# A change to a kernel

A Trainium2 kernel in raw Bass. Each change is traced through the code before it is run; then its result is given, and at the end why.

## The inputs

From the reference program:

~~~python
kernel_name = 'mk_gnn_preln_d4_gnn_r8_7b6047'
~~~

The reference program's inputs, by name, type and shape:

~~~text
x: float32 [6250, 128]
src: int32 [200000]
dst: int32 [200000]
edge_attr_20: float32 [200000, 20]
edge_type_64: int32 [200000]
edge_weight1: float32 [200000, 1]
L0_gnn_W1: float32 [128, 128]
L0_gnn_b1: float32 [128]
L0_gnn_W2: float32 [128, 128]
L0_gnn_b2: float32 [128]
L1_gnn_W_in: float32 [128, 128]
L1_gnn_W_f1: float32 [20, 128]
L1_gnn_b_f1: float32 [128]
L1_gnn_W_f2: float32 [128, 128]
L1_gnn_b_f2: float32 [128]
L1_gnn_W_o1: float32 [128, 128]
L1_gnn_b_o1: float32 [128]
L1_gnn_W_o2: float32 [128, 128]
L1_gnn_b_o2: float32 [128]
L2_gnn_Wl: float32 [128, 128]
L2_gnn_bl: float32 [128]
L2_gnn_Wr: float32 [128, 128]
L2_gnn_br: float32 [128]
L2_gnn_We: float32 [1, 128]
L2_gnn_att: float32 [128]
L2_gnn_bias_out: float32 [128]
L2_gnn_bn_gamma: float32 [128]
L2_gnn_bn_beta: float32 [128]
L3_gnn_rel_embed_weight: float32 [64, 128]
L3_gnn_W: float32 [128, 128]
~~~

## The kernel

This version passes the check below. Parts that the changes do not touch are left out, as marked.

~~~python
from contextlib import ExitStack
import concourse.bass as bass
from concourse import mybir
F32 = mybir.dt.float32
BF16 = mybir.dt.bfloat16
I32 = mybir.dt.int32
ALU = mybir.AluOpType
ACT = mybir.ActivationFunctionType
AX = mybir.AxisListType.X
P = 128
NODES = 6250
D = 128
EDGES = 200000
# ... lines 14 to 16 left out
WIN = (NODES + P - 1) // P
WP = WIN + 1
LAST = NODES - (WIN - 1) * P
KG = 4
GE = KG * P
U = 4
NG = (EDGES // GE + 1 + WIN + U - 1) // U * U
# ... lines 24 to 29 left out
RW = 4
C_WT, C_SRC, C_DST, C_TYPE = 0, 1, 2, 3
TURNS = NG // (2 * U)
MW = 132
M_SRC, M_DST, M_TYPE = 128, 129, 130
NOWHERE = WP * P
BIG = 2.0 ** 100
LOW = -(2.0 ** 90)
FAR = float(1 << 22)
NL = NG + 5 * U
# ... lines 40 to 42 left out
COLS, COL_DST, COL_HIDE, COL_REL, COL_KIND = 16, 0, 4, 8, 12
NS = NG + 4 * U
GP = NL // KG
class Since:
    def __init__(self):
        self.counts = {}
    def __call__(self, sem):
        return self.counts.get(sem.name, 0)
    def cleared(self, sems):
        for sem in sems:
            self.counts[sem.name] = 0
    def passed(self, n, *sems):
        for sem in sems:
            self.counts[sem.name] = self(sem) + n
def program(nc, x, src, dst, attr, etype, weight, W1, b1, W2, b2, W_in, W_f1, b_f1, W_f2, b_f2,
            W_o1, b_o1, W_o2, b_o2, Wl, bl, Wr, br, We, att, bias_out, bn_g, bn_b, rel, WT3, out):
    since = Since()
    top = ExitStack()
    def sb(stack, name, shape, dt=F32):
        return stack.enter_context(nc.sbuf_tensor(name, shape, dt))
    def pb(stack, name, shape, dt=F32):
        return stack.enter_context(nc.psum_tensor(name, shape, dt))
    def sem(name, stack=top):
        return stack.enter_context(nc.semaphore(name))
    def dram(name, shape, dt=F32):
        return nc.dram_tensor(name, shape, dt, kind="Internal").ap()
    with top:
        erec = dram("edge_records", [2 * EP, RW])
        eattr = dram("edge_attributes", [2 * EP, RBF])
        esrc = dram("edge_sources", [2 * EP, 1], I32)
        epos = dram("edge_positions", [2 * EP, 1], I32)
        tpos = dram("target_positions", [EP, 1], I32)
# ... lines 75 to 77 left out
        lists = dram("group_lists", [2, 2, NL], I32)
        bases = dram("group_bases", [2, NL])
        skeys = dram("source_keys", [NS, 2 * GE], BF16)
        scols = dram("source_columns", [NS * P, COLS])
        iota_b = sb(top, "iota_b", [P, P], BF16)
        iota_i = sb(top, "iota_i", [P, P], I32)
        iota_f, half_less = sb(top, "iota_f", [P, P]), sb(top, "half_less", [P, WP + 1])
        ident = sb(top, "ident", [P, P])
        ident_b = sb(top, "ident_b", [P, P], BF16)
        apart_b = sb(top, "apart_b", [P, P], BF16)
        before = sb(top, "before", [P, P])
        ones = sb(top, "ones", [P, P])
        ones_b = sb(top, "ones_b", [P, P], BF16)
        glist = [sb(top, f"glist{o}", [1, 2, NL], I32) for o in range(2)]
# ... lines 92 to 99 left out
        rows = {}
        for name, b in dict(b1=b1, b2=b2, b_o1=b_o1, b_o2=b_o2, bl=bl, br=br).items():
            rows[name] = sb(top, "row_" + name, [1, D]), b
# ... lines 103 to 108 left out
        part_id, part_i = sb(top, "part_id", [P, 2]), sb(top, "part_i", [P, 1], I32)
# ... lines 110 to 112 left out
        loaded, made, cast, chain, stored = (sem(n) for n in ("loaded", "made", "cast", "chain", "stored"))
# ... lines 114 to 118 left out
        n_loads = len(weights) + len(rows) + len(wide) + 4
        with nc.Block() as block:
            @block.sync
            def _(sp):
                for t, w in weights.values():
                    sp.dma_start(t[:, :], w).then_inc(loaded, 16)
                for t, b in rows.values():
# ... lines 126 to 131 left out
                for half in range(2):
                    sp.dma_start(rel_f[half * NTYPE:(half + 1) * NTYPE, :], rel).then_inc(loaded, 16)
                sp.wait_ge(loaded, 16 * n_loads)
            @block.gpsimd
            def _(pool):
                pool.iota(iota_i[:, :], pattern=[[1, P]], base=0, channel_multiplier=0).then_inc(made, 1)
                pool.iota(part_i[:, :], pattern=[[0, 1]], base=0, channel_multiplier=1).then_inc(made, 1)
                pool.memset(ident[:, :], 0.0).then_inc(made, 1)
                pool.memset(before[:, :], 1.0).then_inc(made, 1)
                pool.wait_ge(made, 4)
                pool.affine_select(out=ident[:, :], in_=ident[:, :], compare_op=ALU.not_equal, fill=1.0,
# ... lines 143 to 146 left out
            def _(dve):
# ... lines 148 to 151 left out
                nc.vector.tensor_copy(ident_b[:, :], ident[:, :]).then_inc(cast, 1)
                nc.vector.tensor_scalar(apart_b[:, :], ident[:, :], BIG, -BIG, ALU.mult, ALU.add).then_inc(cast, 1)
# ... lines 154 to 164 left out
        k.nc, k.since, k.link, k.chain, k.linked, k.sem, k.sb, k.pb = nc, since, link, chain, linked, sem, sb, pb
        k.x, k.out = x, out
        k.src, k.dst, k.attr, k.etype, k.weight = src, dst, attr, etype, weight
        k.erec, k.eattr, k.esrc, k.epos, k.tpos, k.mrec, k.table3, k.table, k.lists, k.bases, k.skeys, k.scols = erec, eattr, esrc, epos, tpos, mrec, table3, table, lists, bases, skeys, scols
        k.iota_b, k.iota_f, k.half_less, k.ident, k.ident_b, k.apart_b = iota_b, iota_f, half_less, ident, ident_b, apart_b
        k.before, k.ones, k.ones_b, k.glist, k.gbase = before, ones, ones_b, glist, gbase
        k.gsame, k.gfresh = gsame, gfresh
        k.weights, k.rows, k.wide, k.w_f1, k.bf1, k.rel2, k.part_id = weights, rows, wide, w_f1, bf1, rel2, part_id
        k.banks = pb(top, "banks", [P, 8, 512])
        k.psum = [k.banks[:, i, :] for i in range(8)]
        k.staging, k.staging_t = staging, staging_t
        k.src_win = k.staging[:, :].bitcast(BF16)[:, 0:J]
        k.src_id, k.src_base = k.staging_t[:, 0:NG], k.staging_t[:, NG:2 * NG]
        k.attr_copied = sem("attr_copied")
# ... lines 179 to 182 left out
        k.near = sb(top, "near", [P, WP, 3 * D], BF16)
        k.stat = [sb(top, f"stat{i}", [P, WIN]) for i in range(2)]
        k.top, k.stored, k.begun, k.loading = top, stored, sem("begun"), sem("loading")
        k.stage = {n: sem(n) for n in (
            "staged", "turned", "turned_sb", "multiplied", "epilogued", "bulk_act", "bulk_pe",
            "rel_ready", "onehot_ready", "onehot_turned", "onehotT_ready", "summed", "added",
            "attr_turned", "attrT_ready", "hidden_ready", "size_ready", "exps_ready", "logs_ready", "positive_ready",
            "soft_ready", "off_ready",
            "filter_ready", "far_ready", "biased", "message_ready", "index_ready",
            "edge_term", "near_ready", "in1", "in2", "in3", "edge_dot", "scores", "spread", "group_max", "kinds_ready", "kept",
# ... lines 193 to 199 stand in the diff
        layernorm_relu(k)
        publish(k, k.hs, True)
        segment_sums(k, 0)
        node_product(k, "W1", "b1", k.hs, k.hs, "relu", add=k.acc)
        node_product(k, "W2", "b2", k.hs, k.xs, "add")
        layernorm_relu(k)
        node_product(k, "W_in", None, k.hs, k.hs, "copy")
# ... lines 207 to 215 left out
        with nc.sbuf_tensor("right", [P, WIN, D], F32) as right:
# ... lines 217 to 240 left out
def pack_edges(k):
    nc, link, sem, sb = k.nc, k.link, k.sem, k.sb
    pads = (WIN * P, NOWHERE, 0)
    with ExitStack() as own:
        ends = [sb(own, n, [P, J], I32) for n in ("e_src", "e_dst", "e_type")]
        e_wt = sb(own, "e_wt", [P, J])
        win_i = sb(own, "win_i", [P, J], I32)
# ... lines 248 to 256 left out
        mixed, mixed_i = sb(own, "mixed", [P, 1]), sb(own, "mixed_i", [P, 1], I32)
        cleared, packed, rec_out, windowed, signed, counted = (
            sem(n) for n in ("cleared", "packed", "rec_out", "windowed", "signed", "counted"))
        end_in = [sem(f"end_in{i}") for i in range(4)]
        turned_up, found = sem("turned_up"), sem("found")
# ... lines 262 to 266 left out
        with nc.Block() as block:
# ... lines 268 to 284 left out
            def _(pool):
                ri = rec[:, :, :].bitcast(I32)
# ... lines 287 to 299 left out
            def _(pe):
                pe.wait_ge(windowed, 1)
                nc.tensor.matmul(k.psum[0][0:P - 1, 0:1], k.ident_b[:, 1:P], win[0][:, 0:1], start=True, stop=True)\
                    .then_inc(turned_up, 1)
                pe.wait_ge(found, 1)
                nc.tensor.matmul(k.psum[1][:, 0:2], k.ones[:, :], dropped[:, :], start=True, stop=True).then_inc(turned_up, 1)
                for o in range(2):
                    pe.wait_ge(counted, o + 1)
                    nc.tensor.matmul(k.psum[2 + o][:, 0:WP], k.ones[:, :], own_count[o][:, :], start=True, stop=True)\
                        .then_inc(turned_up, 1)
            @block.vector
            def _(dve):
# ... lines 312 to 324 left out
                link(dve, nc.vector.tensor_tensor(dropped[0:P - 1, 1:2], win[0][0:P - 1, J - 1:J], k.psum[0][0:P - 1, 0:1],
                                                  ALU.is_gt))
                dve.sem_inc(found, 1)
                for w in range(WP):
                    link(dve, nc.vector.tensor_scalar(seen[0][:, :], win[0][:, :], float(w), None, ALU.is_equal, ALU.add,
                                                      accum_out=own_count[0][:, w:w + 1]))
                dve.sem_inc(counted, 1)
                dve.wait_ge(turned_up, 2)
                link(dve, nc.vector.tensor_reduce(mixed[:, :], k.psum[1][:, 0:2], AX, ALU.max))
# ... lines 334 to 338 left out
                for o in range(2):
                    dve.wait_ge(turned_up, 3 + o)
                    link(dve, nc.vector.tensor_copy(count[o][:, :], k.psum[2 + o][:, 0:WP]))
        a = [sb(own, f"scan{i}", [P, WP]) for i in range(2)]
        groups, groups_i = sb(own, "groups", [P, WP]), sb(own, "groups_i", [P, WP], I32)
        gi_i, gi = sb(own, "gi_i", [GP, KG], I32), sb(own, "gi", [GP, KG])
# ... lines 345 to 347 left out
        gw_i, gs_i = [sb(own, f"gwi{o}", [GP, KG], I32) for o in range(2)], [sb(own, f"gsi{o}", [GP, KG], I32) for o in range(2)]
        gb = [sb(own, f"gb{o}", [GP, KG]) for o in range(2)]
        numbered, listed, list_out, list_in = sem("numbered"), sem("listed"), sem("list_out"), sem("list_in")
# ... lines 351 to 359 left out
        with nc.Block() as block:
# ... lines 361 to 364 left out
            def _(dve):
                dve.wait_ge(numbered, 1)
                link(dve, nc.vector.tensor_copy(gi[:, :], gi_i[:, :]))
                for o in range(2):
                    ends_at = scan(dve, count[o], WP)
                    link(dve, nc.vector.tensor_tensor(first[o][:, :], ends_at[:, 0:WP], count[o][:, :], ALU.subtract))
                    link(dve, nc.vector.tensor_scalar(groups_i[:, :], count[o][:, :], float(GE - 1), None, ALU.add))
# ... lines 372 to 378 left out
                    link(dve, nc.vector.scalar_tensor_tensor(groups[:, 0:WIN], groups[:, 0:WIN], -float(GE),
# ... lines 380 to 383 left out
                    link(dve, nc.vector.scalar_tensor_tensor(gs[o][:, :], gi[:, :], float(GE), gs[o][:, :], ALU.mult, ALU.add))
                    link(dve, nc.vector.tensor_scalar(gs[o][:, :], gs[o][:, :], float(EDGES), None, ALU.min))
                    if o == 0:
                        link(dve, nc.vector.scalar_tensor_tensor(gs[o][:, :], mixed[0:GP, :].to_broadcast([GP, KG]), float(EP),
# ... lines 388 to 390 left out
                    nc.vector.tensor_scalar(gb[o][:, :], gw[o][:, :], float(P), None, ALU.mult).then_inc(listed, 1)
                dve.wait_ge(list_in, 64)
                for o in range(2):
# ... lines 394 to 396 left out
                    link(dve, nc.vector.tensor_scalar(k.gfresh[o][:, :], same[:, :], -BIG, BIG, ALU.mult, ALU.add))
# ... lines 398 to 410 left out
        pos_i = sb(own, "pos_i", [P, J], I32)
# ... lines 412 to 414 left out
        part, part_to = sb(own, "part", [P, T, RW]), sb(own, "part_to", [P, T], I32)
        part_src, part_attr = sb(own, "part_src", [P, T, 1], I32), sb(own, "part_attr", [P, T, RBF])
        pads_out, part_in, part_out, part_free, scattering = (
            sem(n) for n in ("pads_out", "part_in", "part_out", "part_free", "scattering"))
        ranked, pos_ready, pos_out, moved, src_back = (sem(n) for n in ("ranked", "pos_ready", "pos_out", "moved", "src_back"))
        earlier, attr_out = sem("earlier"), sem("attr_out")
# ... lines 421 to 423 left out
        with nc.Block() as block:
            @block.tensor
            def _(pe):
                nc.tensor.matmul(k.psum[0][:, 0:WP], k.before[:, :], own_count[0][:, :], start=True, stop=True).then_inc(earlier, 1)
            @block.vector
            def _(dve):
# ... lines 430 to 432 left out
                with if_mixed(dve):
                    nc.vector.tensor_scalar(pos[:, :], win[0][:, :], float(WIN), FAR, ALU.is_ge, ALU.mult).then_inc(ranked, 1)
                    for w in range(WP):
                        dve.wait_ge(ranked, 1 + 4 * w)
                        nc.vector.tensor_scalar(seen[0][:, :], win[0][:, :], float(w), None, ALU.is_equal).then_inc(ranked, 1)
# ... lines 438 to 477 left out
            def _(pool):
                with if_mixed(pool):
                    pool.sem_inc(part_free, 1)
                    with pool.Fori(0, NCH, 1) as c:
                        pool.wait_ge(part_in, c * PART + PART)
                        pool.sem_inc(scattering, 1)
# ... lines 484 to 490 left out
                        pool.sem_inc(part_free, 1)
                    pool.sem_inc(moved, 1)
        by_turn = lambda t: t.rearrange("p (t u) -> p t u", u=2 * U)[:, 0:WP, 0]
        with nc.Block() as block:
            @block.tensor
            def _(pe):
                nc.tensor.matmul(k.psum[0][:, 0:WP], k.before[:, :], own_count[1][:, :], start=True, stop=True).then_inc(earlier, 1)
# ... lines 498 to 505 left out
def load_nodes(k):
    nc, link, xs = k.nc, k.link, k.xs
    zeroed, x_in = k.sem("zeroed"), k.sem("x_in")
    k.valid = k.sb(k.top, "valid", [P, 1])
    valid_i = k.sb(k.top, "valid_i", [P, 1], I32)
    with nc.Block() as block:
        @block.vector
        def _(dve):
# ... lines 514 to 516 left out
            link(dve, nc.vector.tensor_scalar(k.valid[:, :], k.valid[:, :], float(LAST), None, ALU.is_lt))
            link(dve, nc.vector.memset(k.near[:, WIN, :], 0.0))
# ... lines 519 to 528 left out
def layernorm_relu(k):
# ... lines 530 to 552 left out
    k.since.passed(2, by_act)
def split_near(k, t):
    nc = k.nc
    with nc.Block() as block:
        @block.vector
        def _(dve):
            parts = [k.near[:, 0:WIN, i * D:(i + 1) * D] for i in range(3)]
            split3(nc, lambda ins: k.link(dve, ins), *parts, t[:, :, :], k.acc[:, 0:WIN, 0:D])
def publish(k, t, split):
# ... lines 562 to 566 left out
    with nc.Block() as block:
        @block.sync
        def _(sp):
            if split:
                sp.dma_start(k.table3.rearrange("(w p) c -> p w c", p=P), k.near[:, :, :]).then_inc(out, 16)
# ... lines 572 to 576 left out
    k.since.passed(16 if split else 32, out)
TILES = 7
def node_product(k, W, bias, src, dst, how, add=None):
    assert WIN % TILES == 0
    nc, n = k.nc, TILES * D
    staged, turned, turned_sb, multiplied, epilogued = (k.stage[x] for x in ("staged", "turned", "turned_sb", "multiplied", "epilogued"))
# ... lines 583 to 585 left out
    row = k.rows[bias][0] if bias else None
    turns = WIN // TILES
    with nc.Block() as block:
        @block.vector
        def _(dve):
            dve.sem_inc(epilogued, 1)
            with dve.Fori(0, turns) as i:
                win = bass.ds(i * TILES, TILES)
# ... lines 594 to 615 left out
        def _(pe):
            with pe.Fori(0, turns) as i:
                pe.wait_ge(staged, s + i + 1)
                for w in range(TILES):
                    last = nc.tensor.transpose(all_banks[:, w * D:(w + 1) * D], k.staging[:, w * D:(w + 1) * D], k.ident[:, :])
# ... lines 621 to 629 left out
        def _(act):
            with act.Fori(0, turns) as i:
                act.wait_ge(turned, t + i + 1)
                nc.scalar.activation(k.staging_t[:, :], all_banks[:, 0:n], ACT.Copy).then_inc(turned_sb, 1)
    k.since.passed(turns, staged, turned, turned_sb, multiplied)
    k.since.passed(2 * turns + 1, epilogued)
    if how == "leaky":
        k.since.passed(turns, k.stage["bulk_pe"])
def shifted_softplus(k):
# ... lines 639 to 655 left out
    k.since.passed(3, by_act)
# ... lines 657 to 665 left out
class Counts:
    def __init__(self, eng):
        self.eng, self.kept = eng, {}
    def turn(self):
# ... lines 670 to 676 left out
class Stages:
    def __init__(self, k, leads):
        self.sems = [k.stage[name] for name in leads]
        self.lead = dict(zip([sem.name for sem in self.sems], leads.values()))
        assert not any(k.since(sem) for sem in self.sems)
        k.since.passed(1, *self.sems)
    def start(self, eng, *sems):
        for sem in sems:
            eng.sem_inc(sem, CREDIT - self.lead[sem.name])
    def wait(self, eng, now, sem, g, a, behind=0):
        eng.wait_ge(sem, now(g, a - behind + 1 + CREDIT - self.lead[sem.name]))
def skewed(eng, *stages, counts=None, turn=U):
    most = max(lead for lead, _ in stages)
    for n in range(-most, 0):
        for lead, stage in stages:
            if n + lead >= 0:
                stage(0, n + lead)
    with eng.Fori(0, NG, turn) as g:
        if counts:
            counts.turn()
        for u in range(turn):
            for lead, stage in stages:
                stage(g, u + lead)
def in_slot(u, lead):
    return len(range(u, NG + lead, U))
def per_slot(since, sems, each, lead):
    for u, sem in enumerate(sems):
        since.passed(each * in_slot(u, lead), sem)
def window(eng, k, o, g):
    return bass.ds(eng.value_load(k.glist[o][0:1, 0, bass.ds(g, 1)], min_val=0, max_val=WIN), 1)
def first_edge(eng, k, o, g):
    return eng.value_load(k.glist[o][0:1, 1, bass.ds(g, 1)], min_val=0, max_val=EDGES + (EP if o == 0 else 0))
def segment_sums(k, o):
# ... lines 710 to 715 left out
    s_row, s_pool = [k.since(x) for x in (k.loads_in if o else k.rows_in)], [k.since(x) for x in k.pool_done]
    LOAD, HOT, SUM, ADD = (6 if o else 1), 1, 0, 0
    S = 2 * U if o else U
    row_in = k.loads_in if o else k.rows_in
    with ExitStack() as own:
        rows = k.sb(own, f"sum_rows{o}", [P, S, KG, width])
        rel = k.sb(own, f"sum_rel{o}", [P, U, KG])
        hot = k.sb(own, f"sum_hot{o}", [P, U, KG, P], BF16 if o == 0 else F32)
        far = k.sb(own, "sum_far", [P, U, KG, 3 * D], BF16) if o == 0 else None
# ... lines 725 to 731 stand in the diff
            mine = k.sb(own, "src_mine", [P, J], BF16)
            ranks = k.banks[:, 4:8, :].rearrange("p b c -> p (b c)")[:, 0:J]
            unit = k.psum[3][:, 0:1]
            pos, pos_i = k.sb(own, "src_pos", [P, J]), k.sb(own, "src_pos_i", [P, J], I32)
            ranked, pos_ready, pos_out = k.sem("src_ranked", own), k.sem("src_pos_ready", own), k.sem("src_pos_out", own)
        with nc.Block() as block:
            @block.sync
            def _(sp):
                now = Counts(sp)
                def load(g, a):
                    sp.wait_ge(summed, now(g, s_sum + a + 1))
                    if o:
                        sp.wait_ge(noted, now(g, a + 1))
                    e0 = first_edge(sp, k, o, g + a)
# ... lines 746 to 768 stand in the diff
                        sp.dma_start(k.epos[half * EP:(half + 1) * EP, :].rearrange("(p j) a -> p (j a)", p=P), pos_i[:, :])\
                            .then_inc(pos_out, 16)
                    sp.wait_ge(pos_out, 32)
            if o == 0:
                @block.gpsimd
                def _(pool):
                    now = Counts(pool)
                    def gather(g, a):
                        u = a % U
                        pool.wait_ge(row_in[a % S], now(g, s_row[a % S] + 16 * (a // S + 1), 16 // S))
                        pool.wait_ge(summed, now(g, s_sum + a + 1))
                        pool.sem_inc(k.begun, 1)
                        for q in range(KG):
                            pool.indirect_dma_start(
                                far[:, u, q, :], None, k.table3[:, :],
                                bass.IndirectOffsetOnAxis(ap=rows[:, a % S, q, C_SRC:C_SRC + 1].bitcast(I32), axis=0))\
                                .then_inc(k.pool_done[u], 16)
                    skewed(pool, (SUM, gather), counts=now, turn=2 * U)
            else:
                @block.gpsimd
                def _(pool):
                    now = Counts(pool)
                    pool.sem_inc(noted, S)
# ... lines 792 to 804 stand in the diff
            def _(dve):
                if o:
                    nc.vector.memset(none[:, :], 0.0).then_inc(hidden, 1)
                nc.vector.memset(cur[:, :, :], 0.0)
                nc.vector.memset(k.acc[:, :, :], 0.0).then_inc(added, 2)
                now = Counts(dve)
                def one_hot(g, a):
                    u = a % U
# ... lines 813 to 820 stand in the diff
                    for q in range(KG):
                        last = nc.vector.tensor_scalar(hot[:, u, q, :], k.iota_b[:, :], near[:, q:q + 1], None, ALU.is_equal)
                    last.then_inc(onehot_ready, 1)
                def add(g, a):
                    u = a % U
                    dve.wait_ge(summed, now(g, s_sum + S + a + 1))
                    dve.wait_ge(added, now(g, s_add + 2 + a))
                    dve.wait_ge(kept, now(g, s_kept + a + 1))
                    nc.vector.scalar_tensor_tensor(cur[:, u, :], cur[:, (u - 1) % U, :], k.gsame[o][:, bass.ds(g + a, 1)],
                                                   k.psum[a % 2][:, 0:D], ALU.mult, ALU.add).then_inc(added, 1)
                def rank(g, a):
                    w = bass.ds(g, 1)
# ... lines 833 to 848 left out
                skewed(dve, (HOT, one_hot), (ADD, add), *(((0, lambda g, a: None if isinstance(g, int) else rank(g, a)),) if o == 0 else ()),
                       counts=now, turn=2 * U)
                if o == 0:
                    dve.wait_ge(ranked, NG)
                    nc.vector.tensor_copy(pos_i[:, :], pos[:, :]).then_inc(pos_ready, 1)
            @block.scalar
            def _(act):
                now = Counts(act)
                act.sem_inc(kept, U)
                def keep(g, a):
                    act.wait_ge(added, now(g, s_add + 2 + a + 1))
                    act.sem_inc(k.loading, 1)
                    act.wait_ge(kept, now(g, s_kept + U + a))
                    act.sem_inc(k.loading, 1)
                    w = window(act, k, o, g + a)
# ... lines 864 to 875 stand in the diff
                now = Counts(pe)
                def total(g, a):
                    u = a % U
                    pe.wait_ge(onehot_ready, now(g, s_hot + a + 1))
                    pe.wait_ge(added, now(g, s_add + a + 1))
                    if o == 0:
                        pe.wait_ge(k.pool_done[u], now(g, s_pool[u] + 16 * KG * (a // U + 1), 16 * KG // U))
                    for q in range(KG):
                        for part in range(3 if o == 0 else 1):
                            rhs = far[:, u, q, part * D:(part + 1) * D] if o == 0 else rows[:, a % S, q, 0:D]
                            last = nc.tensor.matmul(k.psum[a % 2][:, 0:D], hot[:, u, q, :], rhs,
                                                    start=q == 0 and part == 0, stop=q == KG - 1 and part == (2 if o == 0 else 0))
                    last.then_inc(summed, 1)
                    if o:
# ... lines 890 to 896 stand in the diff
    k.since.passed(NG + S, summed)
    k.since.passed(NG + U, kept)
    k.since.passed(NG + 2, added)
    if o:
        k.since.passed(NG + S, noted)
# ... lines 902 to 908 stand in the diff
    if o == 0:
        per_slot(k.since, k.pool_done, 16 * KG, 0)
def filter_messages(k):
    nc, st = k.nc, k.stage
    ATTR, HIDDEN, POSITIVE, HOT, TURN, SOFT, FILTER, MESSAGE = 6, 5, 4, 4, 3, 2, 1, 0
    LOAD, SLOTS = 7, 2 * U
    stages = Stages(k, dict(
# ... lines 916 to 926 left out
    with ExitStack() as own:
        sb = lambda name, shape, dt=F32: k.sb(own, name, shape, dt)
        rows, pos = sb("f_rows", [P, SLOTS, KG, RW]), sb("f_pos", [P, SLOTS, KG], I32)
        attr = sb("f_attr", [P, SLOTS, KG, RBF])
        rows_in = [k.sem(f"f_rows_in{u}", own) for u in range(SLOTS)]
        rel, hot = sb("f_rel", [P, SLOTS, KG]), sb("f_hot", [P, U, KG, P], BF16)
        hot_t, attr_t = sb("f_hot_t", [P, U, GE], BF16), sb("f_attr_t", [RBF, 2, GE])
        size, logs, positive, soft = (sb(n, [P, s, GE]) for n, s in (("f_size", U), ("f_logs", U), ("f_pos_part", U), ("f_soft", 2)))
        tmp, index, off = sb("f_tmp", [P, KG, D]), sb("f_index", [P, U, KG], I32), sb("f_off", [P, KG])
        msg = sb("f_msg", [P, U, KG, MW])
        pad = k.staging[0:pads // 8, 0:MW].unsqueeze(1)
        pad_i = pad[:, :, :].bitcast(I32)
        hot_ps = k.psum[0].bitcast(BF16)[:, 0:GE]
        attr_ps = k.psum[1][0:RBF, :]
        hidden_ps, far_ps, filter_ps = k.psum[2:4], k.psum[4:6], k.psum[6:8]
        padded = k.sem("padded")
        def loaded(now, g, a):
            return now(g, 48 * (a // SLOTS + 1), 48 // SLOTS)
        with nc.Block() as block:
            @block.sync
            def _(sp):
# ... lines 948 to 952 left out
                def load(g, a):
# ... lines 954 to 956 left out
                    sp.dma_start(rows[:, u, :, :].rearrange("p q c -> p (q c)"),
                                 k.erec[bass.ds(e0, GE), :].rearrange("(p q) c -> p (q c)", q=KG)).then_inc(rows_in[u], 16)
                    sp.dma_start(attr[:, u, :, :].rearrange("p q c -> p (q c)"),
                                 k.eattr[bass.ds(e0, GE), :].rearrange("(p q) c -> p (q c)", q=KG)).then_inc(rows_in[u], 16)
                    sp.dma_start(pos[:, u, :], k.epos[bass.ds(e0, GE), :].rearrange("(p q) c -> p (q c)", q=KG))\
                        .then_inc(rows_in[u], 16)
                skewed(sp, (LOAD, load), counts=now, turn=SLOTS)
                sp.wait_ge(padded, 18)
                for u in range(SLOTS):
                    sp.wait_ge(rows_in[u], 48 * len(range(u, NG + LOAD, SLOTS)))
            @block.gpsimd
            def _(pool):
                now = Counts(pool)
                def scatter(g, a):
                    u = a % U
                    wait(pool, now, message_ready, g, a)
                    pool.sem_inc(k.begun, 1)
                    for q in range(KG):
                        pool.indirect_dma_start(
                            k.mrec[:, :], bass.IndirectOffsetOnAxis(ap=index[:, u, q:q + 1], axis=0), msg[:, u, q, :], None,
                            bounds_check=EDGES - 1, oob_is_err=False).then_inc(k.pool_done[u], 16)
                skewed(pool, (MESSAGE, scatter), counts=now, turn=SLOTS)
                for u in range(U):
                    pool.wait_ge(k.pool_done[u], s_pool + 16 * KG * NG // U)
            @block.vector
            def _(dve):
# ... lines 983 to 988 left out
                def one_hot(g, a):
                    u, s = a % U, a % SLOTS
                    dve.wait_ge(rows_in[s], loaded(now, g, a))
                    nc.vector.tensor_scalar(rel[:, s, :], rows[:, s, :, C_DST].bitcast(I32),
                                            k.gbase[0][:, bass.ds(g + a, 1)], None, ALU.subtract).then_inc(rel_ready, 1)
                    wait(dve, now, rel_ready, g, a)
                    wait(dve, now, onehot_turned, g, a, U)
                    for q in range(KG):
                        last = nc.vector.tensor_scalar(hot[:, u, q, :], k.iota_b[:, :], rel[:, s, q:q + 1], None, ALU.is_equal)
# ... lines 998 to 1011 left out
                def message(g, a):
                    u, b, s = a % U, a % 2, a % SLOTS
                    wait(dve, now, index_ready, g, a, 1)
                    nc.vector.tensor_scalar(off[:, :], rel[:, s, :], float(P), FAR, ALU.is_ge, ALU.mult).then_inc(off_ready, 1)
# ... lines 1016 to 1018 left out
                    nc.vector.tensor_copy(msg[:, u, :, M_SRC:M_SRC + 3].bitcast(I32), rows[:, s, :, C_SRC:C_SRC + 3].bitcast(I32))
# ... lines 1020 to 1025 left out
                    for q in range(KG):
                        last = nc.vector.scalar_tensor_tensor(msg[:, u, q, 0:D], tmp[:, q, :], rows[:, s, q, C_WT:C_WT + 1],
                                                              far_ps[b][:, q * D:(q + 1) * D], ALU.mult, ALU.mult)
                    last.then_inc(message_ready, 1)
                skewed(dve, (SOFT, softplus), (HOT, one_hot), (POSITIVE, positives), (MESSAGE, message), counts=now, turn=SLOTS)
            @block.scalar
            def _(act):
                now = Counts(act)
                start(act, attrT_ready, size_ready, exps_ready, logs_ready, onehotT_ready)
                def turn_attr(g, a):
                    wait(act, now, attr_turned, g, a)
                    nc.scalar.activation(attr_t[:, a % 2, :], attr_ps, ACT.Copy).then_inc(attrT_ready, 1)
                def turn(g, a):
                    wait(act, now, onehot_turned, g, a)
                    nc.scalar.activation(hot_t[:, a % U, :], hot_ps, ACT.Copy).then_inc(onehotT_ready, 1)
# ... lines 1041 to 1054 left out
                skewed(act, (ATTR, turn_attr), (TURN, turn), (HIDDEN, sizes), counts=now, turn=SLOTS)
            @block.tensor
            def _(pe):
                now = Counts(pe)
                start(pe, attr_turned, hidden_ready, onehot_turned, far_ready, filter_ready)
                def turn(g, a):
# ... lines 1061 to 1065 left out
                def turn_attr(g, a):
                    pe.wait_ge(rows_in[a % SLOTS], loaded(now, g, a))
                    wait(pe, now, attrT_ready, g, a, 1)
                    for q in range(KG):
                        last = nc.tensor.transpose(attr_ps[:, q * P:(q + 1) * P], attr[:, a % SLOTS, q, :], k.ident[:, :])
# ... lines 1071 to 1086 left out
                skewed(pe, (HIDDEN, hidden), (ATTR, turn_attr), (TURN, turn), (FILTER, filters), counts=now, turn=SLOTS)
    per_slot(k.since, k.pool_done, 16 * KG, MESSAGE)
def near_rows(pe, k, o, g, ps, hot_t, ready, value, stop=True):
# ... lines 1090 to 1092 left out
    for q in range(KG):
        for part in range(3):
            last = nc.tensor.matmul(ps[:, q * D:(q + 1) * D], hot_t[:, q * P:(q + 1) * P], k.near[:, w, part * D:(part + 1) * D]
                                    .rearrange("p a d -> p (a d)"), start=part == 0, stop=stop and part == 2)
    return last
def attention(k, layer):
    nc, st, o = k.nc, k.stage, layer
    HOT, TURN, SCORE, MAX, SUM, ADD = 5, 4, 3, 2, 1, 0
    NEAR = TURN if o == 0 else SCORE
    stages = Stages(k, dict(rel_ready=HOT, kinds_ready=HOT, onehot_ready=HOT, onehot_turned=TURN, onehotT_ready=TURN,
                            edge_term=NEAR, near_ready=NEAR, in1=SCORE, in2=SCORE, in3=SCORE, edge_dot=SCORE, scores=SCORE,
                            spread=MAX, group_max=MAX, exp_in=MAX, weighed=MAX, shrink=MAX, prob_turned=MAX, prob_ready=SUM,
                            summed=SUM, added=ADD))
# ... lines 1106 to 1111 left out
    width, key, other = (RW, C_DST, C_SRC) if o == 0 else (MW, M_SRC, M_DST)
# ... lines 1113 to 1116 left out
    with ExitStack() as own:
        sb = lambda name, shape, dt=F32: k.sb(own, f"{name}{o}", shape, dt)
        rows, rel, hide = sb("a_rows", [P, U, KG, width]), sb("a_rel", [P, U, KG]), sb("a_hide", [P, U, KG])
# ... lines 1120 to 1127 left out
        before, bounded, factor = sb("a_before", [P, U]), sb("a_bounded", [P, U]), sb("a_factor", [P, U])
# ... lines 1129 to 1132 left out
        with nc.Block() as block:
            @block.sync
            def _(sp):
                now = Counts(sp)
                sp.sem_inc(kept, 16 * U)
                def load(g, a):
                    wait(sp, now, scores, g, a, U)
                    e0 = first_edge(sp, k, o, g + a)
                    sp.dma_start(rows[:, a % U, :, :].rearrange("p q c -> p (q c)"),
                                 records[bass.ds(e0, GE), :].rearrange("(p q) c -> p (q c)", q=KG)).then_inc(k.rows_in[a % U], 16)
                def keep(g, a):
                    wait(sp, now, added, g, a)
                    sp.sem_inc(k.loading, 1)
                    sp.wait_ge(kept, now(g, 16 * (U + a), 16))
                    sp.sem_inc(k.loading, 1)
# ... lines 1148 to 1152 left out
                sp.wait_ge(kept, 16 * (U + NG))
            @block.gpsimd
            def _(pool):
                now = Counts(pool)
                def gather(g, a):
# ... lines 1158 to 1160 left out
                    pool.sem_inc(k.begun, 1)
# ... lines 1162 to 1168 left out
            def _(dve):
# ... lines 1170 to 1177 left out
                def one_hot(g, a):
# ... lines 1179 to 1182 left out
                    if o:
                        nc.vector.tensor_copy(kind[:, u, :], rows[:, u, :, M_TYPE].bitcast(I32)).then_inc(kinds_ready, 1)
# ... lines 1185 to 1191 left out
                    nc.vector.tensor_scalar(hide[:, u, :], rel[:, u, :], float(P), -BIG, ALU.is_ge, ALU.mult).then_inc(onehot_ready, 1)
# ... lines 1193 to 1237 left out
                skewed(dve, *(((SCORE, meet), (HOT, one_hot), (MAX, node_max), (ADD, add)) if o == 0 else
                              ((HOT, one_hot), (MAX, node_max), (ADD, add))), (SCORE, score_edges),
                       counts=now, turn=2 * U)
            @block.scalar
            def _(act):
                now = Counts(act)
                start(act, onehotT_ready, edge_term, weighed, shrink, prob_ready)
                def take_prob(g, a):
# ... lines 1246 to 1248 left out
                    nc.scalar.activation(prob[:, b, :], prob_ps, ACT.Copy).then_inc(prob_ready, 1)
                def turn(g, a):
# ... lines 1251 to 1254 left out
                    nc.scalar.activation(hot_t[:, u, :], hot_ps[:, 0:GE], ACT.Copy).then_inc(onehotT_ready, 1)
# ... lines 1256 to 1273 left out
                skewed(act, (SUM, take_prob), *(((TURN, turn), (MAX, weigh), (NEAR, terms)) if o == 0 else
                                               ((NEAR, terms), (MAX, weigh), (TURN, turn))),
                       counts=now, turn=2 * U)
            @block.tensor
            def _(pe):
# ... lines 1279 to 1288 left out
                def turn(g, a):
# ... lines 1290 to 1335 left out
def relation(k):
    nc, o = k.nc, 1
    LOAD, GATHER, HOT, NEAR, SCORE, MAX, WEIGH, ADD = 7, 6, 5, 4, 3, 2, 1, 0
    S, H = 2 * U, 4
# ... lines 1340 to 1347 left out
    with ExitStack() as own:
        sb = lambda name, shape, dt=F32: k.sb(own, "r_" + name, shape, dt)
# ... lines 1350 to 1353 left out
        gmax, before, factor = sb("gmax", [P, 1]), sb("before", [P, S]), sb("factor", [P, S])
# ... lines 1355 to 1359 left out
        def slot_count(now, g, a, each, n, base=0):
            return now(g, base + each * (a // n + 1), each // n)
        with nc.Block() as block:
            @block.sync
            def _(sp):
                now = Counts(sp)
                sp.sem_inc(kept, 16 * S)
                def load(g, a):
# ... lines 1368 to 1370 left out
                    sp.dma_start(keys[:, a % H, :], k.skeys[bass.ds(n, 1), :].broadcast_to([P, 2 * GE])).then_inc(loads_in[a % S], 16)
                    sp.dma_start(cols[:, a % S, :], k.scols[bass.ds(n * P, P), :]).then_inc(loads_in[a % S], 16)
                def keep(g, a):
                    wait(sp, now, added, g, a)
                    sp.sem_inc(k.loading, 1)
                    sp.wait_ge(kept, now(g, 16 * (S + a), 16))
                    sp.sem_inc(k.loading, 1)
# ... lines 1378 to 1380 left out
                for u in range(S):
                    sp.wait_ge(loads_in[u], s_load[u] + len(range(u, NG + LOAD, S)) * 32)
                sp.wait_ge(kept, 16 * (S + NG))
            @block.gpsimd
            def _(pool):
                now = Counts(pool)
                def gather(g, a):
# ... lines 1388 to 1390 left out
                    pool.sem_inc(k.begun, 1)
# ... lines 1392 to 1398 left out
            def _(dve):
# ... lines 1400 to 1406 left out
                def one_hots(g, a):
# ... lines 1408 to 1414 left out
                    dve.sem_inc(keys_taken, 1)
                def score_edges(g, a):
# ... lines 1417 to 1427 left out
                    nc.vector.tensor_tensor(score[:, u, :], raw[:, :], cols[:, u, COL_HIDE:COL_HIDE + KG], ALU.add).then_inc(masked, 1)
# ... lines 1429 to 1477 left out
            def _(pe):
                now = Counts(pe)
                start(pe, near_ready, spread, summed)
                def near(g, a):
# ... lines 1482 to 1509 left out
def gat_output(k):
# ... lines 1511 to 1515 left out
    with ExitStack() as own:
        part, mean = k.sb(own, "bn_part", [P, D]), k.sb(own, "bn_mean", [P, D])
        scale = k.sb(own, "bn_scale", [P, D])
        with nc.Block() as block:
            @block.vector
            def _(dve):
# ... lines 1522 to 1528 left out
                for i, t in enumerate((hs[:, :, :], acc[:, 0:WIN, 0:D])):
# ... lines 1530 to 1537 left out
                    else:
                        nc.vector.tensor_scalar(scale[:, :], k.psum[0][:, 0:D], 1.0 / NODES, 1e-5, ALU.mult, ALU.add).then_inc(by_act, 1)
# ... lines 1540 to 1552 left out
            def _(pe):
                for i in range(2):
                    pe.wait_ge(by_pe, p + 2 * i + 1)
                    nc.tensor.matmul(k.psum[0][:, 0:D], k.ones[:, :], part[:, :], start=True, stop=True).then_inc(by_pe, 1)
    k.since.passed(4, by_act, by_pe)
def relation_output(k):
# ... lines 1559 to 1562 left out
    with ExitStack() as own:
        col, row, top = k.sb(own, "top_col", [P, 1]), k.sb(own, "top_row", [1, 1]), k.sb(own, "top_all", [P, 1])
        with nc.Block() as block:
            @block.vector
            def _(dve):
                nc.vector.tensor_reduce(col[:, :], acc[:, 0:WIN, D + 1], AX, ALU.min).then_inc(by_pe, 1)
                dve.wait_ge(by_pe, p + 2)
                nc.vector.tensor_reduce(row[:, :], k.psum[0][0:1, 0:P], AX, ALU.min).then_inc(by_pe, 1)
# ... lines 1571 to 1587 left out
            def _(pe):
                pe.wait_ge(by_pe, p + 1)
                nc.tensor.transpose(k.psum[0][0:1, 0:P], col[:, :], k.ident[:, :]).then_inc(by_pe, 1)
                pe.wait_ge(by_pe, p + 3)
                nc.tensor.matmul(k.psum[1][:, 0:1], k.ones[0:1, :], row[:, :], start=True, stop=True).then_inc(by_pe, 1)
# ... lines 1593 to 1623 left out
~~~

## The check

Each version is built for the chip and then run in the instruction-level simulator with its race detector on. The run must end, and the outputs must be finite and agree with the reference within bounds. A version can fail by a data race, a semaphore race, a deadlock, NaN or inf, wrong values, a read of memory that it has not written, or a refusal by the build. The simulator fills memory that was never written with NaN and refuses most reads of bytes that still belong to an earlier tile.

## Change 1, to the kernel above

~~~diff
--- before.py
+++ after.py
@@ -193,7 +193,7 @@
             "keys_taken", "masked", "noted", "hidden", "keys_turned", "keys_ready",
             "exp_in", "weighed", "shrink", "prob_turned", "prob_ready")}
         k.rows_in = [sem(f"rows_in{u}") for u in range(U)]
-        k.keys_out = [sem(f"keys_out{u}") for u in range(U)]
+        k.keys_out = [sem(f"keys_out{u}") for u in range(2 * U)]
         k.loads_in, k.gathered = ([sem(f"{n}{u}") for u in range(2 * U)] for n in ("loads_in", "gathered"))
         k.pool_done = [sem(f"pool_done{u}") for u in range(U)]
         load_nodes(k)
@@ -725,7 +725,7 @@
         cur = k.sb(own, f"sum_cur{o}", [P, U, D])
         noted, hidden, keys_turned, keys_ready = (st[x] for x in ("noted", "hidden", "keys_turned", "keys_ready"))
         if o:
-            scol, skey = k.sb(own, "sum_cols", [P, U, COLS]), k.sb(own, "sum_keys", [2 * KG, U, P], BF16)
+            scol, skey = k.sb(own, "sum_cols", [P, S, COLS]), k.sb(own, "sum_keys", [2 * KG, S, P], BF16)
             none = k.sb(own, "sum_none", [P, COLS])
             assert not any(k.since(x) for x in (noted, hidden, keys_turned, keys_ready, *k.keys_out))
         if o == 0:
@@ -746,23 +746,13 @@
                     sp.dma_start(rows[:, a % S, :, :].rearrange("p q c -> p (q c)"),
                                  records[bass.ds(e0, GE), :].rearrange("(p q) c -> p (q c)", q=KG))\
                         .then_inc(row_in[a % S], 16)
-                def store(g, a):
-                    u, n = a % U, g + a
-                    sp.wait_ge(keys_ready, now(g, 2 + a + 1))
-                    sp.dma_start(k.scols[bass.ds(n * P, P), :], scol[:, u, :]).then_inc(k.keys_out[u], 16)
-                    sp.dma_start(k.skeys[bass.ds(n, 1), :].rearrange("a (r e) -> (a r) e", e=P), skey[:, u, :]).then_inc(k.keys_out[u], 16)
                 if o:
-                    for u in range(U):
-                        sp.sem_inc(k.keys_out[u], 32)
                     sp.wait_ge(hidden, 1)
                     for n in range(NG, NS):
                         sp.dma_start(k.scols[n * P:(n + 1) * P, :], none[:, :]).then_inc(k.stored, 16)
                         sp.dma_start(k.skeys[n, :].rearrange("(p q) -> p q", p=P), none[:, 0:KG].bitcast(BF16)).then_inc(k.stored, 16)
                     sp.wait_ge(k.stored, s_stored + 32 * (NS - NG))
-                skewed(sp, (LOAD, load), *(((SUM, store),) if o else ()), counts=now, turn=2 * U)
-                if o:
-                    for u in range(U):
-                        sp.wait_ge(k.keys_out[u], 32 * (1 + NG // U))
+                skewed(sp, (LOAD, load), counts=now, turn=2 * U)
                 if o == 0:
                     sp.wait_ge(pos_ready, 1)
                     for half in range(2):
@@ -792,13 +782,13 @@
                     def note(g, a):
                         u = a % U
                         pool.wait_ge(row_in[a % S], now(g, s_row[a % S] + 16 * (a // S + 1), 16 // S))
-                        pool.wait_ge(k.keys_out[u], now(g, 32 * (a // U + 1), 32 // U))
+                        pool.wait_ge(k.keys_out[a % S], now(g, 32 * (a // S + 1), 32 // S))
                         pool.sem_inc(k.begun, 1)
-                        nc.gpsimd.tensor_copy(scol[:, u, COL_DST:COL_DST + KG].bitcast(I32), rows[:, a % S, :, M_DST].bitcast(I32))
-                        nc.gpsimd.tensor_copy(scol[:, u, COL_KIND:COL_KIND + KG], rows[:, a % S, :, M_TYPE].bitcast(I32)).then_inc(noted, 1)
+                        nc.gpsimd.tensor_copy(scol[:, a % S, COL_DST:COL_DST + KG].bitcast(I32), rows[:, a % S, :, M_DST].bitcast(I32))
+                        nc.gpsimd.tensor_copy(scol[:, a % S, COL_KIND:COL_KIND + KG], rows[:, a % S, :, M_TYPE].bitcast(I32)).then_inc(noted, 1)
                         pool.wait_ge(rel_ready, now(g, s_rel + a + 1))
                         pool.sem_inc(k.begun, 1)
-                        nc.gpsimd.tensor_scalar(scol[:, u, COL_HIDE:COL_HIDE + KG], scol[:, u, COL_REL:COL_REL + KG], float(P), -BIG,
+                        nc.gpsimd.tensor_scalar(scol[:, a % S, COL_HIDE:COL_HIDE + KG], scol[:, a % S, COL_REL:COL_REL + KG], float(P), -BIG,
                                                 ALU.is_ge, ALU.mult).then_inc(hidden, 1)
                     skewed(pool, (SUM, note), counts=now, turn=2 * U)
             @block.vector
@@ -813,8 +803,8 @@
                     dve.wait_ge(row_in[a % S], now(g, s_row[a % S] + 16 * (a // S + 1), 16 // S))
                     dve.wait_ge(summed, now(g, s_sum + S - U + a + 1))
                     if o:
-                        dve.wait_ge(k.keys_out[u], now(g, 32 * (a // U + 1), 32 // U))
-                    near = scol[:, u, COL_REL:COL_REL + KG] if o else rel[:, u, :]
+                        dve.wait_ge(k.keys_out[a % S], now(g, 32 * (a // S + 1), 32 // S))
+                    near = scol[:, a % S, COL_REL:COL_REL + KG] if o else rel[:, u, :]
                     nc.vector.tensor_scalar(near, rows[:, a % S, :, key].bitcast(I32), k.gbase[o][:, bass.ds(g + a, 1)],
                                             None, ALU.subtract).then_inc(rel_ready, 1)
                     dve.wait_ge(rel_ready, now(g, s_rel + a + 1))
@@ -864,12 +854,20 @@
                     nc.scalar.activation(k.acc[:, w, 0:D], cur[:, a % U, :].unsqueeze(1), ACT.Copy).then_inc(kept, 1)
                 if o:
                     act.sem_inc(keys_ready, 2)
+                    for v in range(S):
+                        act.sem_inc(k.keys_out[v], 32)
                 def take_keys(g, a):
-                    u = a % U
+                    v, n = a % S, g + a
                     act.wait_ge(keys_turned, now(g, a + 1))
-                    act.wait_ge(k.keys_out[u], now(g, 32 * (a // U + 1), 32 // U))
-                    nc.scalar.activation(skey[:, u, :], k.psum[2 + a % 2][0:2 * KG, 0:P], ACT.Copy).then_inc(keys_ready, 1)
+                    act.wait_ge(k.keys_out[v], now(g, 32 * (a // S + 1), 32 // S))
+                    nc.scalar.activation(skey[:, v, :], k.psum[2 + a % 2][0:2 * KG, 0:P], ACT.Copy).then_inc(keys_ready, 1)
+                    act.dma_start(k.scols[bass.ds(n * P, P), :], scol[:, v, :]).then_inc(k.keys_out[v], 16)
+                    act.wait_ge(keys_ready, now(g, 2 + a + 1))
+                    act.dma_start(k.skeys[bass.ds(n, 1), :].rearrange("a (r e) -> (a r) e", e=P), skey[:, v, :]).then_inc(k.keys_out[v], 16)
                 skewed(act, (ADD, keep), *(((SUM, take_keys),) if o else ()), counts=now, turn=2 * U)
+                if o:
+                    for v in range(S):
+                        act.wait_ge(k.keys_out[v], 32 * (1 + NG // S))
             @block.tensor
             def _(pe):
                 pe.sem_inc(summed, S)
@@ -890,7 +888,7 @@
                         pe.wait_ge(noted, now(g, S + a + 1))
                         pe.wait_ge(hidden, now(g, 1 + a + 1))
                         pe.wait_ge(keys_ready, now(g, a + 1))
-                        nc.tensor.transpose(k.psum[2 + a % 2][0:2 * KG, 0:P], scol[:, u, COL_REL:COL_REL + 2 * KG], k.ident[:, :])\
+                        nc.tensor.transpose(k.psum[2 + a % 2][0:2 * KG, 0:P], scol[:, a % S, COL_REL:COL_REL + 2 * KG], k.ident[:, :])\
                             .then_inc(keys_turned, 1)
                 skewed(pe, (SUM, total), counts=now, turn=2 * U)
     k.since.passed(NG + HOT, rel_ready, onehot_ready)
@@ -902,7 +900,7 @@
         k.since.passed(NG + 1, hidden)
         k.since.passed(NG, keys_turned)
         k.since.passed(NG + 2, keys_ready)
-        k.since.passed(32 * (NG // U + 1), *k.keys_out)
+        k.since.passed(32 * (NG // S + 1), *k.keys_out)
         k.since.passed(32 * (NS - NG), k.stored)
     for u in range(S):
         k.since.passed(16 * len(range(u, NG + LOAD, S)), row_in[u])
~~~

### Trace

1. Hunks in order.
 - `k.keys_out`: 4 semaphores become `2 * U` = 8.
 - `sum_cols` and `sum_keys`: U=4 slots become S=8 for `o=1`. That is 256 → 512 B and 1024 → 2048 B per partition.
 - sync: `store`, its credit increments and its final waits are removed; only `load` is left in `skewed`.
 - gpsimd `note`: waits on `keys_out[a % S]` and writes `scol[:, a % S]`.
 - vector `one_hot`: the same re-indexing.
 - scalar: gives 32 credits to each of 8 semaphores. `take_keys` now issues both stores, and final waits follow.
 - tensor: the transpose reads `scol[:, a % S, ...]`.
 - Bookkeeping: `32 * (NG // S + 1)`.

2. Constants. WIN = 49 and 200000 // 512 = 390, so NG = (390+1+49+3)//4*4 = 440. For `o=1`, S = 8, NG//S = 55 and every loop turn is 8. Slot v takes groups v, v+8, ..., v+432, which is 55 groups. Each semaphore ends at 32 + 55*32 = 1792, equal to both `32 * (1 + NG // S)` and the `passed` amount. The assert wants all eight unused before; the only printed uses of the name are in this function. The growth is 1280 B, and no total can be formed. The four extra semaphores stand beside roughly a hundred printed ones, against the 256 on the core, of which some are reserved.

3. Credits and thresholds. `act.sem_inc(k.keys_out[v], 32)` runs before `skewed(act, ...)`.
 - Pool, group 0: a=0, needs 32, which the credit meets.
 - Pool, group 8: g=8, a=0, needs 32 + 4*8 = 64, so credit plus both stores of group 0.
 - Pool, group 439: g=432, a=7, needs 32 + 1728 = 1760, so the store of group 431.
 - Vector, group 8: reached at g=0 as a=8, needs 32*(8//8+1) = 64, the same.
 - Vector, group 440: g=432, a=8, needs 64 + 1728 = 1792, all of slot 0's stores. These exist, the last being group 432's.
 The rate 32//S = 4 times g advances 32 per turn of 8. All three engines agree. The body of `Counts` is left out, but the argument form is that of the row waits (16 // S).

4. Can a wait on `keys_out` be met by the wrong mixture? Two DMAs share one semaphore, and the Trainium skill's DMA page warns that partial completions of two in-flight DMAs may fill a count. Here each threshold asks for the full 32 of the pair. The next pair on the slot is issued only after `act.wait_ge(k.keys_out[v], now(g, 32 * (a // S + 1), 32 // S))`, so at most one pair is in flight per semaphore. Group n's pair also follows `keys_turned`, hence `hidden` for n, hence the pool's and the vector engine's waits for that slot. No waiter can be overtaken. The credit is ordered before the first DMA by scalar's own wait.

5. Does the first store read complete columns? It sends all 16 columns of `scol[:, v, :]`.
 - Columns 0..3 and 12..15 are written by the pool copies, the second giving `noted`.
 - Columns 8..11 are written by vector, giving `rel_ready`.
 - Columns 4..7 are written by the pool `tensor_scalar`, giving `hidden`.
 The tensor queue waits for `noted` at S+a+1 and `hidden` at 1+a+1 before the transpose that raises `keys_turned`, and scalar waits for `keys_turned` at a+1. HIDE is not an operand of the transpose, but the wait on `hidden` stands before it. For group 0, `hidden` ≥ 2 requires the `none` memset plus the pool's instruction. The unsignalled DST copy precedes two signalled pool instructions on the same 128 partitions, so each core handles it before its own share of those. All columns are settled.

6. Does the second store read `skey` too early? Scalar program order alone would not suffice after an activation. `act.wait_ge(keys_ready, now(g, 2 + a + 1))` separates them: group 0 needs 3 = credit 2 + its activation, and group 439 needs 442. Only scalar raises this semaphore, so the value means that very activation. The DMA is HWDGE on the scalar queue, without a cast: F32 to F32 and BF16 to BF16. The [8, 128] source matches the rearranged row of 1024. Both operands are SBUF and DRAM, and `n = g + a` uses scalar's own loop value.

7. Slot reuse. Group n+8 overwrites `scol` by pool and vector after the `keys_out` count for n. That includes the scols DMA, itself issued after the transpose of n. `skey` slot v is overwritten by scalar after the same count. The PSUM pair `k.psum[2 + a % 2]` keeps its guard: the transpose of n needs `keys_ready` ≥ n+1, which is credit 2 plus copies through n-2.

8. Is there a wait cycle now that scalar carries stores? Take n=20.
 - Vector `one_hot(21)` needs the stores of 13.
 - These need `keep(13)` before them, hence `add(13)`, which vector issued long before.
 - Scalar at `take_keys(20)` needs `keys_turned` 21, so `total(20)`, `hidden(20)` and copy 18.
 - `hidden(20)` needs the pool slot freed by the stores of 12, already issued.
 - `add(20)` needs `kept` for 16, and scalar reaches `keep(16)` after issuing the stores of 15.
 Every wait leads to an earlier group or to an earlier stage of the same group. At the end, vector's `one_hot(440)` stands before `add(439)` and needs the stores of 432. Scalar's final waits come after all issues. No cycle.

9. Sync without `store`. Load n waits for `summed` = s_sum + n + 1 with credit 8, thus `total(n-8)`, and for `noted`, thus `note(n-8)`. Tensor, vector and pool have all finished with slot n%8. The old store was never needed for this guard, so running earlier is safe. `hidden` ≥ 1 is still taken before any load, so the pool cannot supply that increment.

10. Tail of the loads. LOAD=6 issues groups up to 445, while `one_hot` waits only up to 440. Loads 441..445 write slots 1..5 of `sum_rows1` and no printed line of `segment_sums` waits for them. Did the removed code? `store(439)` was issued on sync after load 445 and awaited. By the Trainium skill's DMA page, a later DMA's completion on the same queue does not prove an earlier one's, so the removed wait was no real guard. Now even that later awaited DMA is gone. Load 445 is released by `total(437)`, whereas scalar's end waits on stores after `total(439)`, so it probably lands first. A later writer of the freed bytes could be reported as a race; the order of phases after this one is left out. This stays a residual risk.

11. Output completeness. Scols and skeys rows 0..439 are awaited by scalar at 1792 on every slot before its part of the block ends. Rows from NG to NS-1 are awaited through `stored`. The destinations are disjoint, so `relation` reads finished rows.

12. Weighing. Counts, slots, operands and the wait graph close. The riskiest new access is scalar's DMA reading all of `scol[:, v, :]`, closed by `act.wait_ge(keys_turned, now(g, a + 1))` through the tensor engine's wait on `hidden`. The unawaited tail loads are the one open point, as a possible data race. The forecast is a pass.

Verdict before the run: it passes the check (chance of passing: 80 in 100).

### Result

The version failed with a data race.

~~~text
RaceCondition: Single-core race (core 0)
WRITE(right) without proper synchronization with prior op WRITE(sum_rows1) that updates loads_in1 to 896, but this WRITE only waited on loads_in1 >= 880. The prior op is SDMA packets on HWDGE queue of SP (qSPDynamicHW) engines 0,1,2,3,4,5,6,7,8,9,10,11,12,13,14,15 (#2319 on engine 0).
Prior Instruction I-4892 :  SP DMACopy out=[dt.float32@sum_rows1_set+528:[[4224, 128], [1, 528]], R64[SP_bcreg0_lo:SP_bcreg0_hi]] in=[dt.float32@message_records_set:R[SP_tmp_4890][[528, 128], [1, 528]], R64[SP_bcreg0_lo:SP_bcreg0_hi]] queue=qSPDynamicHW mode=Copy oob_is_err=True cce_op=AluOpType.bypass single_packet=False ant_dge_precooked=True  update:S[loads_in1]+=16
Current Instruction I-6097 : DVE TensorScalarPtr out=[dt.float32@right_set:R[DVE_tmp_6095][[6272, 128], [1, 896]]] in=[dt.float32@banks_set+1024:[[4096, 128], [1, 896]], 1] op0=AluOpType.mult reverse0=False op1=AluOpType.bypass reverse1=False apply_transpose=False is_tensor_scalar_addr=False is_scalar_tensor_tensor=False is_tensor_tensor_scan=False negate_second_output=False  update:S[epilogued]+=2
~~~

## Trying a fix

Step 10 found this. `loads_in1` reaches 896 = 16 * 56 with load 441; the `right` writer is covered only to 880 = 16 * 55, load 433. The patch makes sync await every slot's issued loads before its block part ends, covering 442 to 445 too.

~~~diff
--- before.py
+++ after.py
@@ -754,4 +754,7 @@
                     sp.wait_ge(k.stored, s_stored + 32 * (NS - NG))
                 skewed(sp, (LOAD, load), counts=now, turn=2 * U)
+                if o:
+                    for u in range(S):
+                        sp.wait_ge(row_in[u], s_row[u] + 16 * len(range(u, NG + LOAD, S)))
                 if o == 0:
                     sp.wait_ge(pos_ready, 1)
~~~

Slots 0 to 5 receive 56 loads and slots 6 and 7 receive 55, which is what `len(range(u, NG + LOAD, S))` gives and what the bookkeeping passes on. Every awaited load has been issued, so the new waits cannot deadlock, and no space or semaphore is added. The stores remain awaited by scalar. The remaining risk is a later race on the keys path in `relation` that this message hid. Chance of passing: 91 in 100.

The patched version passed the check.

The run confirms that awaiting the row loads on sync closes the reported race and brings no deadlock; the patched version was not run on a chip. It is a cure: the loads themselves are awaited. The waits on slots 0, 6 and 7 repeat what `one_hot` already awaits, and no run tested them apart. Sync's part of the block now ends only after the last loads land. The same waits could stand at the end of the vector part.

## Why change 1 failed

The deciding rule builds on the Trainium skill's DMA page: for a load on sync's queue, only the full count of that DMA, or of a later one of the same queue whose strongly ordered increments come from the same engines, proves that it landed. Before the change, `store(439)` followed load 445 on sync's queue, its scols DMA used all 16 engines, and sync awaited `32 * (1 + NG // U)`. The scalar queue's stores have no order against sync's last loads. A chip could be harmed by a late row write over `right`, though the time between probably makes it rare (inferred, not run).

The trace in hindsight. Step 10 found the exact place, then left it as a residual risk. It called the removed wait "no real guard", from the rule that a later DMA on the same queue does not prove an earlier one's completion. That rule bites where the later DMA uses fewer engines. The scols store and the load each have 128 partitions, so k = 16 for both, and the strongly ordered increment on every engine made the old wait a real guard. Step 10 then used "it probably lands first", a timing guess, where the question was order.

The printed code did show a candidate for the freed bytes: `with nc.sbuf_tensor("right", [P, WIN, D], F32) as right:`. The call of `segment_sums(k, 1)` and the first writer of `right` are left out, so only the message shows that it follows and takes those bytes. Step 9's "The old store was never needed for this guard" holds for slot reuse only and hid the store's second duty. Step 12 ranked the open point below a pass.

To carry over. When stores and their final waits move from one DMA queue to another, count the prefetch loads past the last consumer (here up to NG + LOAD) and find the wait that proves they landed before their buffer is freed. A removed wait for the full count of a later DMA of the same queue may have been that proof, if the later DMA used every engine that the load used.
